# Re-timing of the gate transposes, their copy, the first output projection and the second-norm rsqrt in the cross-attention phase

A Trainium2 kernel in raw Bass, reviewed for correctness before it was run.

## The reference

~~~python
import numpy as np
import jax
import jax.numpy as jnp
def _softmax(x, axis=-1):
    return jax.nn.softmax(x, axis=axis)
def _gelu(x):
    return jax.nn.gelu(x, approximate=True)
def _silu(x):
    return jax.nn.silu(x)
def _sigmoid(x):
    return jax.nn.sigmoid(x)
def _layernorm(x, axis=-1, eps=1e-05):
    m = jnp.mean(x, axis=axis, keepdims=True)
    v = jnp.var(x, axis=axis, keepdims=True)
    return (x - m) / jnp.sqrt(v + eps)
def _scatter_add(tgt, idx, src, axis=0):
    return tgt.at[idx].add(src)
def _segment_sum(src, seg, n):
    return jax.ops.segment_sum(src, seg, n)
kernel_name = 'mk_decoder_postln_d1_seqx_r8_305cf8'
def setup_inputs(seed: int=0):
    np.random.seed(seed)
    _w = jnp.asarray
    def _rec_inputs():
        import jax
        import jax.numpy as jnp
        _rk = jax.random.key(seed)
        x = 7.22e-05 + 1 * jax.random.normal(jax.random.fold_in(_rk, 1), (2, 512, 128), jnp.float32)
        _lenS = 512 - jax.random.randint(jax.random.fold_in(_rk, 7), (2,), 0, max(1, 512 // 4) + 1, jnp.int32)
        _lenS2 = 154 - jax.random.randint(jax.random.fold_in(_rk, 8), (2,), 0, max(1, 154 // 4) + 1, jnp.int32)
        _ctx_1024P = jax.random.normal(jax.random.fold_in(_rk, 11), (2, 16, 128), jnp.float32)
        _ctx_1024c = jax.random.dirichlet(jax.random.fold_in(_rk, 511), 0.3 * jnp.ones((16,), jnp.float32), (2, 154))
        _ctx_1024t = jnp.einsum('bsk,bkd->bsd', _ctx_1024c, _ctx_1024P)
        _ctx_1024t = _ctx_1024t * jax.lax.rsqrt(jnp.mean(jnp.square(_ctx_1024t)) + 1e-12) * 0.953939
        ctx_1024 = 4.13588e-05 + 0.999923 * (_ctx_1024t + 0.3 * jax.random.normal(jax.random.fold_in(_rk, 611), (2, 154, 128), jnp.float32))
        return (x, ctx_1024)
    x, ctx_1024 = _rec_inputs()
    def _L0_attn_setup():
        import jax, jax.numpy as jnp
        import numpy as np
        EPS = 1e-06
        H = 16
        def _phi(x):
            return jax.nn.elu(x) + 1.0
        key = jax.random.key(seed)
        ks = jax.random.split(key, 6)
        B, N, D = (4, 1024, 128)
        s = 1.0 / np.sqrt(D)
        return {'x': jax.random.normal(ks[0], (B, N, D), dtype=jnp.float32), 'Wq': jax.random.normal(ks[1], (D, D), dtype=jnp.float32) * s, 'Wk': jax.random.normal(ks[2], (D, D), dtype=jnp.float32) * s, 'Wv': jax.random.normal(ks[3], (D, D), dtype=jnp.float32) * s, 'Wo': jax.random.normal(ks[4], (D, D), dtype=jnp.float32) * s, 'bo': jnp.zeros((D,), dtype=jnp.float32)}
    _L0_attn_all = _L0_attn_setup()
    _L0_attn_in = {k: v for k, v in _L0_attn_all.items() if k in ('Wq', 'Wk', 'Wv', 'Wo', 'bo')}
    del _L0_attn_all
    def _L0_xattn_setup():
        import jax, jax.numpy as jnp
        import numpy as np
        B, S, D, H = (4, 256, 128, 16)
        DEPTH = D // H
        NEG = 10000000000.0
        def _split_heads(x):
            b, s, _ = x.shape
            return x.reshape(b, s, H, DEPTH).transpose(0, 2, 1, 3)
        key = jax.random.key(seed)
        ks = jax.random.split(key, 11)
        sc = 0.02
        return {'q': jax.random.normal(ks[0], (B, S, D), jnp.float32), 'v': jax.random.normal(ks[1], (B, S, D), jnp.float32), 'k': jax.random.normal(ks[2], (B, S, D), jnp.float32), 'Wq': jax.random.normal(ks[3], (D, D), jnp.float32) * sc, 'bq': jnp.zeros((D,), jnp.float32), 'Wk': jax.random.normal(ks[4], (D, D), jnp.float32) * sc, 'bk': jnp.zeros((D,), jnp.float32), 'Wv': jax.random.normal(ks[5], (D, D), jnp.float32) * sc, 'bv': jnp.zeros((D,), jnp.float32), 'Wo': jax.random.normal(ks[6], (D, D), jnp.float32) * sc, 'bo': jnp.zeros((D,), jnp.float32), 'mask': 1}
    _L0_xattn_all = _L0_xattn_setup()
    _L0_xattn_in = {k: v for k, v in _L0_xattn_all.items() if k in ('Wq', 'bq', 'Wk', 'bk', 'Wv', 'bv', 'Wo', 'bo')}
    del _L0_xattn_all
    def _L0_ffn_setup():
        import jax, jax.numpy as jnp
        import numpy as np
        S, B, D = (128, 2, 128)
        E, TOPK = (15, 3)
        F = 128
        FS = 256
        def _uinit(k, shape, out_dim):
            std = out_dim ** (-0.5)
            return jax.random.uniform(k, shape, jnp.float32, -std, std)
        key = jax.random.key(seed)
        ks = jax.random.split(key, 10)
        return {'x': jax.random.normal(ks[0], (S, B, D), jnp.float32), 'gate_w': jax.random.normal(ks[1], (E, D), jnp.float32) * D ** (-0.5), 'fc1_w': _uinit(ks[2], (E, 2 * F, D), 2 * F), 'fc1_b': _uinit(ks[3], (E, 2 * F), 2 * F), 'geglu_mult': jnp.ones((E, F), jnp.float32), 'fc2_w': _uinit(ks[4], (E, D, F), D), 'fc2_b': _uinit(ks[5], (E, D), D), 's_fc1_w': _uinit(ks[6], (2 * FS, D), 2 * FS), 's_fc1_b': _uinit(ks[7], (2 * FS,), 2 * FS), 's_geglu_mult': jnp.ones((FS,), jnp.float32), 's_fc2_w': _uinit(ks[8], (D, FS), D), 's_fc2_b': _uinit(ks[9], (D,), D)}
    _L0_ffn_all = _L0_ffn_setup()
    _L0_ffn_in = {k: v for k, v in _L0_ffn_all.items() if k in ('gate_w', 'fc1_w', 'fc1_b', 'geglu_mult', 'fc2_w', 'fc2_b', 's_fc1_w', 's_fc1_b', 's_geglu_mult', 's_fc2_w', 's_fc2_b')}
    del _L0_ffn_all
    return {'x': x, 'ctx_1024': ctx_1024, 'L0_attn_Wq': _L0_attn_in['Wq'], 'L0_attn_Wk': _L0_attn_in['Wk'], 'L0_attn_Wv': _L0_attn_in['Wv'], 'L0_attn_Wo': _L0_attn_in['Wo'], 'L0_attn_bo': _L0_attn_in['bo'], 'L0_xattn_Wq': _L0_xattn_in['Wq'], 'L0_xattn_bq': _L0_xattn_in['bq'], 'L0_xattn_Wk': _L0_xattn_in['Wk'], 'L0_xattn_bk': _L0_xattn_in['bk'], 'L0_xattn_Wv': _L0_xattn_in['Wv'], 'L0_xattn_bv': _L0_xattn_in['bv'], 'L0_xattn_Wo': _L0_xattn_in['Wo'], 'L0_xattn_bo': _L0_xattn_in['bo'], 'L0_ffn_gate_w': _L0_ffn_in['gate_w'], 'L0_ffn_fc1_w': _L0_ffn_in['fc1_w'], 'L0_ffn_fc1_b': _L0_ffn_in['fc1_b'], 'L0_ffn_geglu_mult': _L0_ffn_in['geglu_mult'], 'L0_ffn_fc2_w': _L0_ffn_in['fc2_w'], 'L0_ffn_fc2_b': _L0_ffn_in['fc2_b'], 'L0_ffn_s_fc1_w': _L0_ffn_in['s_fc1_w'], 'L0_ffn_s_fc1_b': _L0_ffn_in['s_fc1_b'], 'L0_ffn_s_geglu_mult': _L0_ffn_in['s_geglu_mult'], 'L0_ffn_s_fc2_w': _L0_ffn_in['s_fc2_w'], 'L0_ffn_s_fc2_b': _L0_ffn_in['s_fc2_b']}
def reference(x, ctx_1024, L0_attn_Wq, L0_attn_Wk, L0_attn_Wv, L0_attn_Wo, L0_attn_bo, L0_xattn_Wq, L0_xattn_bq, L0_xattn_Wk, L0_xattn_bk, L0_xattn_Wv, L0_xattn_bv, L0_xattn_Wo, L0_xattn_bo, L0_ffn_gate_w, L0_ffn_fc1_w, L0_ffn_fc1_b, L0_ffn_geglu_mult, L0_ffn_fc2_w, L0_ffn_fc2_b, L0_ffn_s_fc1_w, L0_ffn_s_fc1_b, L0_ffn_s_geglu_mult, L0_ffn_s_fc2_w, L0_ffn_s_fc2_b):
    import jax
    import jax.numpy as jnp
    def _L0_attn_ref(x, Wq, Wk, Wv, Wo, bo):
        import jax, jax.numpy as jnp
        import numpy as np
        EPS = 1e-06
        H = 16
        def _phi(x):
            return jax.nn.elu(x) + 1.0
        B, N, D = x.shape
        d = D // H
        def proj(W):
            return (x @ W.T).reshape(B, N, H, d).transpose(0, 2, 1, 3)
        q = _phi(proj(Wq))
        k = _phi(proj(Wk))
        v = proj(Wv)
        kv = jnp.einsum('bhnd,bhne->bhde', k, v)
        numerator = jnp.einsum('bhnd,bhde->bhne', q, kv)
        k_sum = k.sum(axis=2)
        denominator = jnp.einsum('bhnd,bhd->bhn', q, k_sum)[..., None] + EPS
        out = numerator / denominator
        out = out.transpose(0, 2, 1, 3).reshape(B, N, D)
        return out @ Wo.T + bo
    def _L0_xattn_ref(q, v, k, Wq, bq, Wk, bk, Wv, bv, Wo, bo, mask):
        import jax, jax.numpy as jnp
        import numpy as np
        B, S, D, H = (4, 256, 128, 16)
        DEPTH = D // H
        NEG = 10000000000.0
        def _split_heads(x):
            b, s, _ = x.shape
            return x.reshape(b, s, H, DEPTH).transpose(0, 2, 1, 3)
        qh = _split_heads(q @ Wq + bq)
        kh = _split_heads(k @ Wk + bk)
        vh = _split_heads(v @ Wv + bv)
        scale = 1.0 / jnp.sqrt(jnp.asarray(DEPTH, jnp.float32))
        logits = jnp.einsum('bhqd,bhkd->bhqk', qh, kh) * scale
        if mask:
            nd, ns = (logits.shape[-2], logits.shape[-1])
            i = jnp.arange(nd)[:, None]
            j = jnp.arange(ns)[None, :]
            b = (i >= j - ns + nd).astype(logits.dtype)
            logits = logits * b - NEG * (1.0 - b)
        attn = jax.nn.softmax(logits, axis=-1)
        out = jnp.einsum('bhqk,bhkd->bhqd', attn, vh)
        out = out.transpose(0, 2, 1, 3).reshape(q.shape[0], -1, D)
        return out @ Wo + bo
    def _L0_ffn_ref(x, gate_w, fc1_w, fc1_b, geglu_mult, fc2_w, fc2_b, s_fc1_w, s_fc1_b, s_geglu_mult, s_fc2_w, s_fc2_b):
        import jax, jax.numpy as jnp
        import numpy as np
        S, B, D = (128, 2, 128)
        E, TOPK = (15, 3)
        F = 128
        FS = 256
        def _uinit(k, shape, out_dim):
            std = out_dim ** (-0.5)
            return jax.random.uniform(k, shape, jnp.float32, -std, std)
        s, b, d = x.shape
        xt = x.reshape(-1, d)
        T = xt.shape[0]
        logits = xt @ gate_w.T
        scores = jax.nn.softmax(logits, axis=-1)
        topk_w, topk_idx = jax.lax.top_k(scores, TOPK)
        topk_w = topk_w / (jnp.sum(topk_w, axis=-1, keepdims=True) + 1e-20)
        comb = jnp.zeros((T, E), xt.dtype).at[jnp.arange(T)[:, None], topk_idx].add(topk_w)
        h = jnp.einsum('td,efd->etf', xt, fc1_w) + fc1_b[:, None, :]
        xh, g = (h[..., :F], h[..., F:])
        a = jax.nn.gelu(g, approximate=False) * xh * geglu_mult[:, None, :]
        yexp = jnp.einsum('etf,edf->etd', a, fc2_w) + fc2_b[:, None, :]
        y = jnp.einsum('etd,te->td', yexp, comb)
        hs = xt @ s_fc1_w.T + s_fc1_b
        xs, gs = (hs[..., :FS], hs[..., FS:])
        as_ = jax.nn.gelu(gs, approximate=False) * xs * s_geglu_mult
        ys = as_ @ s_fc2_w.T + s_fc2_b
        return (y + ys).reshape(s, b, d)
    x = _layernorm(x + _L0_attn_ref(x, L0_attn_Wq, L0_attn_Wk, L0_attn_Wv, L0_attn_Wo, L0_attn_bo), axis=-1)
    x = _layernorm(x + _L0_xattn_ref(x, ctx_1024, ctx_1024, L0_xattn_Wq, L0_xattn_bq, L0_xattn_Wk, L0_xattn_bk, L0_xattn_Wv, L0_xattn_bv, L0_xattn_Wo, L0_xattn_bo, 1), axis=-1)
    x = _layernorm(x + _L0_ffn_ref(x, L0_ffn_gate_w, L0_ffn_fc1_w, L0_ffn_fc1_b, L0_ffn_geglu_mult, L0_ffn_fc2_w, L0_ffn_fc2_b, L0_ffn_s_fc1_w, L0_ffn_s_fc1_b, L0_ffn_s_geglu_mult, L0_ffn_s_fc2_w, L0_ffn_s_fc2_b), axis=-1)
    return x
_drawn_inputs = setup_inputs
def setup_inputs(seed=0):
    import zlib
    import numpy as np
    out = dict(_drawn_inputs(seed))
    spreads = {'L0_attn_bo': (0.0, 0.1),
     'L0_xattn_bq': (0.0, 2.0),
     'L0_xattn_bk': (0.0, 2.0),
     'L0_xattn_bv': (0.0, 0.352),
     'L0_xattn_bo': (0.0, 0.1),
     'L0_ffn_geglu_mult': (1.0, 0.6),
     'L0_ffn_s_geglu_mult': (1.0, 0.6)}
    factors = {'L0_attn_Wq': 3.654,
     'L0_xattn_Wq': 26.58,
     'L0_xattn_Wk': 24.8,
     'L0_ffn_fc1_b': 8.0,
     'L0_ffn_s_fc1_b': 8.0}
    for name, (base, spread) in spreads.items():
        noise = np.random.default_rng([zlib.crc32(name.encode()), seed]).standard_normal(out[name].shape)
        drawn = base * np.exp(spread * noise) if base else spread * noise
        out[name] = jnp.asarray(drawn.astype(out[name].dtype))
    for name, factor in factors.items():
        out[name] = (out[name] * factor).astype(out[name].dtype)
    return out
~~~

## The kernel before

This version passed the check below.

Parts that the change does not touch are left out, as marked.

~~~python
from contextlib import ExitStack
import concourse.bass as bass
from concourse import mybir
F32 = mybir.dt.float32
F32R = mybir.dt.float32r
BF16 = mybir.dt.bfloat16
ALU = mybir.AluOpType
ACT = mybir.ActivationFunctionType
AX = mybir.AxisListType
P = 128
D = 128
B, N = 2, 512
NT = B * N // P
TPB = N // P
H, DH = 16, 8
NS = 154
C2 = NS - P
QA = N - NS
QB0 = QA - 2 * P
QB = P - QB0
G = 4
E = 15
U = 17
LNEPS = 1e-5
EPS = 1e-6
NEG = -1e10
PAD = -3e38
SCALE = DH ** -0.5
UPL = 4
R = 4
WSPLIT = P
HK = [0,3,6,1,2,3,6,2,3,6]
XA, XB, XC, XD, XE, XF, XG, XH, XI = 5, 8, 1, 14, 0, 5, 8, 9, 1
LAG = 3
assert QB == C2 and QB0 + QB == P and U == 1 + UPL * 4
def build(nc, x, xT, ctxT, wA, boA, wqs, wks, bqs, bks, wv, bv, wo, wop, boX, gateT, w1T, b1, mult,
          w2T, b2, comb_dram, out):
    with ExitStack() as ctx:
        def sb(name, shape, dt=F32):
            return ctx.enter_context(nc.sbuf_tensor(name, shape, dt))
        def sem(name):
            return ctx.enter_context(nc.semaphore(name))
        bank = [ctx.enter_context(nc.psum_tensor(f"bank{i}", [P, 512], F32)) for i in range(8)]
        ident = sb("ident", [P, P])
        ident16 = sb("ident16", [P, P], BF16)
        identr = sb("identr", [P, P], F32R)
        headmask = sb("headmask", [P, P])
        selD = sb("selD", [P, P])
        maskf = sb("maskf", [P, 2, P])
        maskS = sb("maskS", [P, P], BF16)
        maskT = sb("maskT", [P, P], BF16)
        lomask = sb("lomask", [P, 2])
        mcol = sb("mcol", [P, 1])
        x_sb = sb("x_sb", [P, NT, D])
        xT_sb = sb("xT_sb", [P, NT * P])
        wA_sb = sb("wA_sb", [P, 4 * D])
        ctx_sb = sb("ctx_sb", [P, B * NS])
        bo_bc = sb("bo_bc", [P, 3, D])
        wqs_sb = sb("wqs_sb", [P, G, P])
        wks_sb = sb("wks_sb", [P, G, P])
        bqk_sb = sb("bqk_sb", [P, 2, G])
        wv_sb = sb("wv_sb", [P, D])
        wo_sb = sb("wo_sb", [P, D])
        wop_sb = sb("wop_sb", [P, G, D])
        gate_sb = sb("gate_sb", [P, 16])
        w1_sb = sb("w1_sb", [P, U, 2 * P])
        b1_sb = sb("b1_sb", [P, U, 2])
        mult_sb = sb("mult_sb", [P, U])
        w2_sb = sb("w2_sb", [P, U, D])
        b2_sb = sb("b2_sb", [16, D])
        ek = sb("ek", [P, 4, 2, P])
        ksb = sb("ksb", [P, NT, P])
        vsb = sb("vsb", [P, NT, P + 1])
        eq = sb("eq", [P, B, N])
        qT = sb("qT", [P, B, N])
        bd = sb("bd", [P, B, P + H])
        rden = sb("rden", [P, 4, 2, H])
        osb = sb("osb", [P, 4, 2, P])
        oT = sb("oT", [P, 2, 4, P])
        xb = sb("xb", [P, NT, D])
        y = sb("y", [P, NT, D])
        st = sb("st", [P, NT, 6])
        mv = sb("mv", [P, NT, 2])
        lnv = sb("lnv", [P, NT])
        rstd = sb("rstd", [P, NT])
        x1 = sb("x1", [P, NT, D])
        x1b = osb[:].rearrange("p i t d -> p (i t) d")
        epsc = sb("epsc", [P, 1])
        vx = sb("vx", [P, B, 2, D])
        va = sb("va", [P, B, 2, H, 32])
        mvT = sb("mvT", [P, B])
        mv_bc = sb("mv_bc", [P, B, P])
        mv_t2 = sb("mv_t2", [P, B, P])
        cb = sb("cb", [P, B, D])
        fullk = sb("fullk", [P, G, B * NS])
        fullq = fullk
        stacks = sb("stacks", [P, 2, G, B * NS], F32R)
        hisk = sb("hisk", [P, G, B * NS], F32R)
        hisq = hisk
        ks = stacks[:, 0, :, :]
# ... lines 101 to 121 left out
        LG = E + 5
# ... lines 123 to 164 left out
        S = {n: sem(n) for n in names}
        slot_filled = [[sem(f"slot_filled{s}{j}") for j in range(UPL)] for s in range(B)]
        block = ctx.enter_context(nc.Block())
        PAIRS = [(2, 3), (6, 7), (0, 1), (4, 5)]
        POS = {t: 2 * i + j for i, pr in enumerate(PAIRS) for j, t in enumerate(pr)}
        NUMBANK = [4, 5, 0, 1]
        KSTBANK = [7, 2, 3, 6]
        WOBANK = [6, 7]
        ORDER2 = [0, 1, 4, 5, 2, 3, 6, 7]
        HALF = [ORDER2[0:4], ORDER2[4:8]]
        X2BANK = [7, 7]
        WOXBANK = [1, 5]
        OUTBANK = [4, 5]
        WALK = [(0, 7, False), (7, 15, True), (15, 22, False), (22, 30, True), (30, 2 * U, False)]
# ... lines 179 to 243 left out
        def _(pe):
# ... lines 245 to 316 left out
            for b in range(B):
                mm(bank[7][:, b:b + 1], vx[:, b, 0, :], mcol[:], start=True, stop=False)
                i = mm(bank[7][:, b:b + 1], vx[0:C2, b, 1, :], mcol[0:C2, :], start=False, stop=True)
            i.then_inc(S["mean_mm"], 1)
            o_transposes(1)
# ... lines 322 to 348 left out
            def scores(n):
# ... lines 350 to 354 left out
                for j in range(2):
                    v, g = slot(2 * c + j)
                    rows = slice(32 * v, 32 * v + 32)
                    mm(bk[:, j * NS:(j + 1) * NS], qs[rows, g, q0 + QB:q0 + NS], ks[rows, g, q0:q0 + NS],
                       start=(j == 0), stop=False, skip_group_check=True, tile_position=(32 * v, 0))
                for j in range(2):
                    v, g = slot(2 * c + j)
                    rows = slice(32 * v, 32 * v + 32)
                    b0 = 2 * NS + j * C2
                    mm(bk[0:QB, b0:b0 + C2], qs[rows, g, q0:q0 + QB], ks[rows, g, q0:q0 + C2],
                       start=False, stop=False, skip_group_check=True, tile_position=(32 * v, 0))
                mm(bk[0:QB, 2 * NS:2 * NS + 2 * C2].rearrange("p (h n) -> p h n", h=2), ident16[0:QB, 0:QB],
                   maskS[0:QB, 0:C2].unsqueeze(1).broadcast_to([QB, 2, C2]), start=False, stop=False, skip_group_check=True)
                mm(bk[:, 0:2 * NS].rearrange("p (h n) -> p h n", h=2)[:, :, C2:NS], ident16[:],
                   maskS[:].unsqueeze(1).broadcast_to([P, 2, P]), start=False, stop=True, skip_group_check=True)\
                    .then_inc(S["s_mm"], 1)
            def max_transposes(b):
# ... lines 372 to 380 left out
            def scores_T(n):
# ... lines 382 to 387 left out
                for j in range(2):
                    v, g = slot(2 * c + j)
                    rows = slice(32 * v, 32 * v + 32)
                    mm(bk[:, j * NS:(j + 1) * NS], ks[rows, g, q0:q0 + P], qs[rows, g, q0:q0 + NS],
                       start=(j == 0), stop=False, skip_group_check=True, tile_position=(32 * v, 0))
                for j in range(2):
                    v, g = slot(2 * c + j)
                    rows = slice(32 * v, 32 * v + 32)
                    b0 = 2 * NS + j * C2
                    mm(bk[0:C2, b0:b0 + C2], ks[rows, g, q0 + P:q0 + NS], qs[rows, g, q0 + P:q0 + NS],
                       start=False, stop=False, skip_group_check=True, tile_position=(32 * v, 0))
                mm(bk[0:C2, 2 * NS:2 * NS + 2 * C2].rearrange("p (h n) -> p h n", h=2), ident16[0:C2, 0:C2],
                   maskT[0:C2, 0:C2].unsqueeze(1).broadcast_to([C2, 2, C2]), start=False, stop=False, skip_group_check=True)
                mm(bk[:, 0:2 * NS].rearrange("p (h n) -> p h n", h=2)[:, :, 0:P], ident16[:],
                   maskT[:].unsqueeze(1).broadcast_to([P, 2, P]), start=False, stop=True, skip_group_check=True)\
                    .then_inc(S["sT_mm"], 1)
            def pv(b, u):
# ... lines 405 to 409 left out
                for w in range(G):
                    k = G * u + w
                    mm(o[32 * w:32 * w + 32, :], va[:, b, 0, k, :], pT1[:, b, k, :], start=(u % 2 == 0), stop=False,
                       skip_group_check=True, tile_position=(0, 32 * w))
                for w in range(G):
                    k = G * u + w
                    r = mm(o[32 * w:32 * w + 32, P:NS], va[0:C2, b, 1, k, :], pT2[0:C2, b, k, :], start=False, stop=True,
                           skip_group_check=True, tile_position=(0, 32 * w))
                r.then_inc(S["pv_mm"], 1)
# ... lines 419 to 427 left out
            def wo_x(b):
                pe.wait_ge(S["on_ready"], 2 * (b + 1))
                pe.wait_ge(S["ld_wop"], 16)
                pe.wait_ge(S["m_ready"], 32)
                if b:
                    pe.wait_ge(S["oraw_ready"], 4)
                for j in range(2):
                    o = bank[WOXBANK[b]][:, j * P:(j + 1) * P]
                    if j == 0:
                        mm(o, mv_t2[:, b, :], wo_sb[:], start=True, stop=False)
                    for u in range(G):
                        r = mm(o, on[:, b, u, j * P:(j + 1) * P], wop_sb[:, u, :], start=(u == 0 and j == 1),
                               stop=(u == G - 1))
                r.then_inc(S["wox_mm"], 1)
            def x2_transposes(s, part):
                if s:
                    pe.wait_ge(S["rln_ready"], 4)
                for c in (2 * part, 2 * part + 1):
                    pe.wait_ge(S["x2_ready"], 4 * s + c + 1)
                    r = nc.tensor.transpose(bank[X2BANK[s]][:, c * P:(c + 1) * P], x2[:, HALF[s][c], :], ident[:])
                if part:
                    r.then_inc(S["x2T_mm"], 1)
            def router(s):
                pe.wait_ge(S["x2hi_ready"], s + 1)
                pe.wait_ge(S["x2lo_ready"], s + 1)
                pe.wait_ge(S["g_lo"], 1)
                if s:
                    pe.wait_ge(S["rln_ready"], 4)
                for c in range(TPB):
                    o = bank[6][:, c * 16:(c + 1) * 16]
                    q = slice(c * P, (c + 1) * P)
                    mm(o, x2hi[:, s, q], ghi[:], start=True, stop=False)
                    mm(o, x2hi[:, s, q], glo[:], start=False, stop=False)
                    r = mm(o, x2lo[:, s, q], ghi[:], start=False, stop=True)
                r.then_inc(S["lg_mm"], 1)
            def comb_transposes(s):
                pe.wait_ge(S["comb_ready"], s + 1)
                if s == 0:
                    pe.wait_ge(S["qm_ready"], 4)
                for c in range(TPB):
                    r = nc.tensor.transpose(bank[7][0:16, c * P:(c + 1) * P], comb[:, s * TPB + c, :], ident[:])
                r.then_inc(S["cT_mm"], 1)
            for n in range(9):
                scores(n)
            max_transposes(0)
            scores(9)
            for c in range(8):
                scores_T(c)
                if c < 6:
                    scores(10 + c)
                if c >= 3 and c % 2:
                    pv(0, (c - 3) // 2)
                if c == XA:
                    pe.wait_ge(S["qm_ready"], 2)
                    x2_transposes(0, 0)
                    x2_transposes(0, 1)
                if c == XB:
                    router(0)
            if XB == 8:
                router(0)
            max_transposes(1)
            for c in range(8):
                scores_T(8 + c)
                if c == XC:
                    comb_transposes(0)
                if c == 1:
                    pv(0, 3)
                if c == 3:
                    den_bc(0)
                if c == 6:
                    wo_x(0)
                if c >= 3 and c % 2:
                    pv(1, (c - 3) // 2)
            pv(1, 3)
            den_bc(1)
            def fc1(n, s, r):
                pe.wait_ge(S["w1hi_ready"], n + 1)
                pe.wait_ge(S["w1lo_ready"], n + 1)
                pe.wait_ge(S["w1glo_ready"], n + 1)
                for part, (c, signal) in enumerate(((slice(P, 2 * P), "g_mm"), (slice(0, P), "h_mm"))):
                    bk = bank[2 * part + r % 2]
                    if r >= 2:
                        pe.wait_ge(S["gelu_done" if part == 0 else "a_ready"], n - 1)
                    mm(bk[:], w1hi[:, r % R, c], x2hi[:, s, :], start=True, stop=False)
                    mm(bk[:], w1hi[:, r % R, c], x2lo[:, s, :], start=False, stop=False)
                    mm(bk[:], w1lo[:, r % R, c], x2hi[:, s, :], start=False, stop=True).then_inc(S[signal], 1)
            def fc2(n, s, r, last=False):
                pe.wait_ge(S["w2lo_ready"], n + 1)
                pe.wait_ge(S["alo_ready"], n + 1)
                o = bank[OUTBANK[s]][:]
                mm(o, w2hi[:, r % R, :], ahi[:, r % R, :], start=False, stop=False, skip_group_check=True)
                mm(o, w2hi[:, r % R, :], alo[:, r % R, :], start=False, stop=False, skip_group_check=True)
                i = mm(o, w2lo[:, r % R, :], ahi[:, r % R, :], start=False, stop=last, skip_group_check=True)
                i.then_inc(S["fc2_mm"], 1)
            def residual(s):
                mm(bank[OUTBANK[s]][:], identr[:], x2hi[:, s, :], start=True, stop=False, skip_group_check=True)
                mm(bank[OUTBANK[s]][:], identr[:], x2lo[:, s, :], start=False, stop=False, skip_group_check=True)
            def gated_bias(s):
                pe.wait_ge(S["cT_ready"], s + 1)
                pe.wait_ge(S["ld_small"], 48)
                mm(bank[OUTBANK[s]][:], b2_sb[:], combT[:, s, :], start=False, stop=False, skip_group_check=True)
            def y_transposes(s):
                pe.wait_ge(S[f"yT{s}_ready"], 1)
                for k in range(TPB):
                    r = nc.tensor.transpose(bank[6 + s][:, k * P:(k + 1) * P], yT[:, s, k * P:(k + 1) * P], ident[:])
                r.then_inc(S["yt_mm"], 1)
            def ffn_item(n, s, u, r):
                if isinstance(n, int) and n % U == 0 and n:
                    pe.wait_ge(S["y2_ready"], 2)
                    residual(1)
                    gated_bias(1)
                fc1(n, s, r)
                if r >= LAG:
                    m, ms, _ = back(n, s, u, LAG)
                    fc2(m, ms, r - LAG, last=isinstance(m, int) and m == U - 1)
            def attended_x2():
                x2_transposes(1, 0)
                x2_transposes(1, 1)
            pe.wait_ge(S["c_ident16"], 2)
            residual(0)
            gated_bias(0)
            pe.wait_ge(S["p_ready"], 32)
            pe.wait_ge(S["y2_ready"], 1)
            walk(pe, ffn_item, PE_AFTER(wo_x, attended_x2, router, comb_transposes, y_transposes))
            for m in range(2 * U - LAG, 2 * U):
                fc2(m, 1, m, last=(m == 2 * U - 1))
            y_transposes(1)
        @block.gpsimd
        def _(pool):
            pool.memset(vsb[:, :, P:P + 1], 1.0).then_inc(S["c_misc"], 1)
            pool.memset(mcol[:], 1.0 / NS).then_inc(S["c_misc"], 1)
            pool.memset(epsc[:], LNEPS).then_inc(S["c_misc"], 1)
            pool.memset(headmask[:], 1.0).then_inc(S["c_headmask"], 1)
            pool.memset(ident[:], 0.0).then_inc(S["c_zero"], 1)
            pool.wait_ge(S["c_headmask"], 1)
            hm = headmask[:].rearrange("p (h d) -> p h d", d=DH)
            pool.affine_select(out=hm, in_=hm, compare_op=ALU.is_ge, fill=0.0, base=0,
# ... lines 565 to 643 left out
        def _(dve):
# ... lines 645 to 767 left out
            def second_norm(tiles, n0):
                stats(lambda t: y2[:, t, :], st2, mv2, tiles, n0, "st2_done", "mv2_ready")
            def second_apply(tiles, n):
                dve.wait_ge(S["rstd2_ready"], n)
                apply(x2, lambda t: y2[:, t, :], mv2, rstd2, tiles, "x2_ready")
# ... lines 773 to 784 left out
            def o_normalise(b):
                dve.wait_ge(S["c_on0"], 1)
                for hf in range(2):
                    dve.wait_ge(S["rdx_ready"], 2 * b + hf + 1)
                    dve.tensor_tensor(on[:, b, 2 * hf:2 * hf + 2, QB0:2 * P], oraw[:, b, 2 * hf:2 * hf + 2, :],
                                      rdx[:, b, 2 * hf:2 * hf + 2, :], mul_).then_inc(S["on_ready"], 1)
            def attended(b, apply_=True):
                dve.wait_ge(S["wox_mm"], b + 1)
                dve.wait_ge(S["x1b_ready"], 2 * b + 2)
# ... lines 794 to 796 left out
                second_norm((t, t + 1), 4 + 2 * b)
                if apply_:
                    second_apply((t, t + 1), 2 + b)
            def x2_split(b):
                dve.wait_ge(S["x2hi_ready"], b + 1)
                dve.tensor_tensor(x2lo[:, b, :], bank[X2BANK[b]][:], x2hi[:, b, :].bitcast(F32), sub_).then_inc(S["x2lo_ready"], 1)
            def gates_logits(b):
                T = slice(b * TPB, (b + 1) * TPB)
                dve.wait_ge(S["lg_mm"], b + 1)
                dve.wait_ge(S["c_lg0"], 2)
                dve.tensor_copy(lg[:, T, 0:E], bank[6][:, 0:TPB * 16].rearrange("p (t e) -> p t e", e=16)[:, :, 0:E])                    .then_inc(S["lg_ready"], 1)
            def gates(b):
                T = slice(b * TPB, (b + 1) * TPB)
                dve.wait_ge(S["lg_ready"], b + 1)
                for t in range(b * TPB, (b + 1) * TPB):
                    dve.max(top[:, t, :], lg[:, t, 0:E]).then_inc(S["top_ready"], 1)
                dve.wait_ge(S["top_ready"], TPB * (b + 1))
                dve.tensor_copy(vals[:, T, 0:3], top[:, T, 0:3]).then_inc(S["vals_ready"], 1)
                dve.tensor_tensor(dl[:, T, :], lg[:, T, 0:E], top[:, T, 0:1].broadcast_to([P, TPB, E]), sub_).then_inc(S["dl_ready"], 1)
                dve.wait_ge(S["vals_ready"], b + 1)
                for t in range(b * TPB, (b + 1) * TPB):
                    dve.match_replace(rep[:, t, :], vals[:, t, :], lg[:, t, :], PAD).then_inc(S["rep_ready"], 1)
                dve.wait_ge(S["rep_ready"], TPB * (b + 1))
                dve.tensor_tensor(sel[:, T, :], rep[:, T, 0:E], lg[:, T, 0:E], ALU.not_equal).then_inc(S["sel_ready"], 1)
                dve.wait_ge(S["el_ready"], b + 1)
                dve.wait_ge(S["sel_ready"], b + 1)
                dve.tensor_tensor(em[:, T, :], el[:, T, :], sel[:, T, :], mul_).then_inc(S["em_ready"], 1)
                dve.tensor_reduce(zs[:, T], el[:, T, :], AX.X, add_).then_inc(S["zs_ready"], 1)
                dve.wait_ge(S["em_ready"], b + 1)
                dve.tensor_reduce(s3[:, T], em[:, T, :], AX.X, add_).then_inc(S["s3_ready"], 1)
                dve.wait_ge(S["s3_ready"], b + 1)
                dve.wait_ge(S["zs_ready"], b + 1)
                dve.scalar_tensor_tensor(out=dn[:, T], in0=zs[:, T], scalar=1e-20, in1=s3[:, T], op0=mul_, op1=add_)                    .then_inc(S["dn_ready"], 1)
                dve.wait_ge(S["dn_ready"], b + 1)
                dve.reciprocal(rd[:, T], dn[:, T]).then_inc(S["rd_ready"], 1)
                dve.wait_ge(S["rd_ready"], b + 1)
                dve.wait_ge(S["c_comb0"], 1)
                dve.tensor_tensor(comb[:, T, 0:E], em[:, T, :], rd[:, T].unsqueeze(2).broadcast_to([P, TPB, E]), mul_)                    .then_inc(S["comb_ready"], 1)
            for n in range(8):
                maxima(n)
                if n == 4:
                    dve.wait_ge(S["ld_gate"], 16)
                    dve.wait_ge(S["c_gate0"], 1)
                    dve.tensor_copy(ghi[:], gate_sb[:]).then_inc(S["g_hi"], 1)
                    dve.wait_ge(S["g_hi"], 1)
                    dve.tensor_tensor(glo[:], gate_sb[:], ghi[:].bitcast(F32), sub_).then_inc(S["g_lo"], 1)
                    dve.tensor_copy(identr[:], ident[:]).then_inc(S["c_ident16"], 1)
            maxima_split(0, 0)
            maxima(8)
            maxima_split(0, 1)
            for n in range(9, 16):
                maxima(n)
                if n == 9:
                    dve.wait_ge(S["y2a_ready"], 4)
                    second_norm((0, 1, 4, 5), 0)
                if n == 10:
                    second_apply((0, 1, 4, 5), 1)
                if n == XD:
                    x2_split(0)
            maxima_split(1, 0)
            if XE == 0:
                gates_logits(0)
            maxima_split(1, 1)
            if XE == 1:
                gates_logits(0)
            gates(0)
            dve.wait_ge(S["ld_small"], 48)
            dve.wait_ge(S["ld_w1"], 16)
            dve.wait_ge(S["ld_w2"], 16)
            b1g_stage(0, 0, 0)
            b1g_stage(1, 1, 1)
            for n in range(R):
                w1glo_stage(n, n, n)
                w2lo_stage(n, n, n)
            o_normalise(0)
            attended(0)
            o_normalise(1)
            def act_product(n, u, r):
                dve.wait_ge(S["gc_ready"], n + 1)
                dve.wait_ge(S["h_mm"], n + 1)
                if r >= 2:
                    dve.wait_ge(S["alo_ready"], n - 1)
                dve.scalar_tensor_tensor(out=a[:, r % 2, :], in0=bank[2 + r % 2][:],
                                         scalar=b1_sb[:, bass.ds(u, 1), 0:1].rearrange("p a b -> p (a b)"),
                                         in1=gl[:, r % 2, :], op0=add_, op1=mul_).then_inc(S["a_ready"], 1)
            def act_lo(n, r):
                dve.wait_ge(S["ahi_ready"], n + 1)
                dve.tensor_tensor(alo[:, r % R, :], a[:, r % 2, :], ahi[:, r % R, :].bitcast(F32), sub_)\
                    .then_inc(S["alo_ready"], 1)
            def dve_item(n, s, u, r):
                static = isinstance(n, int)
                if r >= 1:
                    m, _, mu = back(n, s, u, 1)
                    act_product(m, mu, r - 1)
                if r >= 2:
                    m, _, mu = back(n, s, u, 2)
                    act_lo(m, r - 2)
                if r >= 2:
                    m, _, mu = back(n, s, u, 2)
                    if r - 2 >= R:
                        w2lo_stage(m, mu, r - 2)
                    if not static or n + 2 < 2 * U:
                        m, _, mu = back(n, s, u, -2)
                        w1glo_stage(m, mu, r + 2)
                        dve.wait_ge(S["gelu_done"], n - 1)
                if not static or n + 2 < 2 * U:
                    m, _, mu = back(n, s, u, -2)
                    b1g_stage(m, mu, r + 2)
            def third_norm(b):
                dve.wait_ge(S["yt_mm"], b + 1)
                T = range(b * TPB, (b + 1) * TPB)
                src = lambda t: bank[6 + t // TPB][:, (t % TPB) * P:(t % TPB + 1) * P]
                stats(src, st3, mv3, T, 4 * b, "st3_done", "mv3_ready")
            def third_apply(b):
                T = range(b * TPB, (b + 1) * TPB)
                src = lambda t: bank[6 + t // TPB][:, (t % TPB) * P:(t % TPB + 1) * P]
                dve.wait_ge(S["rstd3_ready"], b + 1)
                apply(res, src, mv3, rstd3, T, "res_ready")
            walk(dve, dve_item, hooks((HK[3], lambda: attended(1, apply_=False)), (HK[4], lambda: second_apply((6, 7), 3)),
                                      (HK[5], lambda: x2_split(1)), (HK[6], lambda: (gates_logits(1), gates(1))), (21, lambda: third_norm(0))))
            n = 2 * U - 1
            act_lo(n - 1, n - 1)
            w2lo_stage(n - 1, U - 2, n - 1)
            w2lo_stage(n, U - 1, n)
            act_product(n, U - 1, n)
            act_lo(n, n)
            third_apply(0)
            third_norm(1)
            third_apply(1)
        @block.scalar
        def _(act):
            def A(out, in_, f, **kw):
                return nc.scalar.activation(out, in_, f, **kw)
            act.preload_act_table_set("natural_log_exp_and_others")
            for b in range(B):
                act.dma_start(xT_sb[:, b * N:(b + 1) * N], xT[:, b * N:(b + 1) * N]).then_inc(S[f"ld_xT{b}"], 16)
            for i in range(4):
                o = bank[i][:].rearrange("p (t n) -> p t n", t=2)
                act.wait_ge(S["kv_mm"], i + 1)
                A(ek[:, i, :, :], o[:, :, 0:P], ACT.Exp).then_inc(S["ek_done"], 1)
                A(vsb[:, 2 * i:2 * i + 2, 0:P], o[:, :, P:2 * P], ACT.Copy).then_inc(S["v_ready"], 1)
            for b in range(B):
                act.wait_ge(S["q_mm"], b + 1)
                A(eq[:, b, :], bank[4 + b][:], ACT.Exp).then_inc(S["eq_done"], 1)
            def rsqrt(mv_view, ln_view, rs_view, n, names):
# ... lines 942 to 959 left out
            act.wait_ge(S["lomask_ready"], 2)
            for g in range(G):
                act.wait_ge(S["qst_full"], g + 1)
                A(hisq[:, g, :], fullq[:, g, :], ACT.Copy, scale=lomask[:, 0:1]).then_inc(S["qst_his"], 1)
            def probabilities(n):
                b, c = divmod(n, 8)
                bk = bank[2 + n % 2]
                act.wait_ge(S["sT_mm"], n + 1)
                A(pT1[:, b, 2 * c:2 * c + 2, :], bk[:, 0:2 * NS].rearrange("p (h n) -> p h n", h=2), ACT.Exp).then_inc(S["p_ready"], 1)
                A(pT2[0:C2, b, 2 * c:2 * c + 2, :], bk[0:C2, 2 * NS:2 * NS + 2 * C2].rearrange("p (h n) -> p h n", h=2), ACT.Exp)                    .then_inc(S["p_ready"], 1)
            def o_copy(b, hf):
                act.wait_ge(S["pv_mm"], 4 * b + 2 * hf + 2)
                A(oraw[:, b, 2 * hf:2 * hf + 2, :], bank[4 + hf][:, 0:2 * NS].rearrange("p (u n) -> p u n", u=2), ACT.Copy)                    .then_inc(S["oraw_ready"], 1)
            def attended_rsqrt(b):
                t = slice(b * TPB + 2, b * TPB + 4)
                act.wait_ge(S["mv2_ready"], 6 + 2 * b)
                rsqrt(mv2[:, t, 1], lnv2[:, t], rstd2[:, t], 2 + b, ("lnv2_done", "rstd2_ready"))
            def x2_hi(b):
                act.wait_ge(S["x2T_mm"], b + 1)
                A(x2hi[:, b, :], bank[X2BANK[b]][:], ACT.Copy).then_inc(S["x2hi_ready"], 1)
            def gate_exp(b):
                T = slice(b * TPB, (b + 1) * TPB)
                act.wait_ge(S["dl_ready"], b + 1)
                A(el[:, T, :], dl[:, T, :], ACT.Exp).then_inc(S["el_ready"], 1)
            def comb_copy(s):
                act.wait_ge(S["cT_mm"], s + 1)
                A(combT[:, s, :], bank[7][0:16, :], ACT.Copy).then_inc(S["cT_ready"], 1)
            def den_inverse(b):
                for hf in range(2):
                    act.wait_ge(S["db_mm"], 2 * b + hf + 1)
                    if b == 0:
                        act.wait_ge(S["qs_ready"], G)
                    A(rdx[:, b, 2 * hf:2 * hf + 2, :], bank[6 + hf][:, 0:2 * NS].rearrange("p (u n) -> p u n", u=2), ACT.Ln)\
                        .then_inc(S["rln_ready"], 1)
                for hf in range(2):
                    act.wait_ge(S["rln_ready"], 2 * b + hf + 1)
                    A(rdx[:, b, 2 * hf:2 * hf + 2, :], rdx[:, b, 2 * hf:2 * hf + 2, :], ACT.Exp, scale=-1.0)\
                        .then_inc(S["rdx_ready"], 1)
            def w1hi_stage(u, r):
                A(w1hi[:, r % R, :], w1_sb[:, bass.ds(u, 1), :].rearrange("p a n -> p (a n)"), ACT.Copy).then_inc(S["w1hi_ready"], 1)
            def w2hi_stage(u, r):
                A(w2hi[:, r % R, :], w2_sb[:, bass.ds(u, 1), :].rearrange("p a n -> p (a n)"), ACT.Copy,
                  scale=mult_sb[:, bass.ds(u, 1)]).then_inc(S["w2hi_ready"], 1)
            for n in range(16):
                probabilities(n)
                if n == XI:
                    act.wait_ge(S["mv2_ready"], 4)
                    rsqrt(var_of(mv2, 0), tiles_of(lnv2, 0), tiles_of(rstd2, 0), 1, ("lnv2_done", "rstd2_ready"))
                if n == XF:
                    x2_hi(0)
                if n == XG:
                    gate_exp(0)
                if n == XH:
                    comb_copy(0)
                if n == 7:
                    o_copy(0, 0)
                if n == 7:
                    act.wait_ge(S["ld_w1"], 16)
                    act.wait_ge(S["ld_w2"], 16)
                    act.wait_ge(S["ld_small"], 48)
                    for r in range(R):
                        w1hi_stage(r, r)
                        w2hi_stage(r, r)
                if n == 9:
                    o_copy(0, 1)
                if n == 11:
                    den_inverse(0)
                if n == 14:
                    attended_rsqrt(0)
            o_copy(1, 0)
            o_copy(1, 1)
            den_inverse(1)
            def gelu(n, r):
                act.wait_ge(S["g_mm"], n + 1)
                act.wait_ge(S["b1g_ready"], n + 1)
                A(gl[:, r % 2, :], bank[r % 2][:], ACT.Gelu, bias=b1g[:, r % R:r % R + 1]).then_inc(S["gelu_done"], 1)
            def act_hi(n, r):
                act.wait_ge(S["a_ready"], n + 1)
                if r >= R:
                    act.wait_ge(S["fc2_mm"], n - R + 1)
                A(ahi[:, r % R, :], a[:, r % 2, :], ACT.Copy).then_inc(S["ahi_ready"], 1)
            def act_item(n, s, u, r):
                if r >= 2:
                    m, _, mu = back(n, s, u, 2)
                    act_hi(m, r - 2)
                    if r - 2 >= R:
                        w2hi_stage(mu, r - 2)
                gelu(n, r)
                if r >= 2 and (not isinstance(n, int) or n + 2 < 2 * U):
                    _, _, mu = back(n, s, u, -2)
                    w1hi_stage(mu, r + 2)
            def with_exp_table(step):
                act.preload_act_table_set("natural_log_exp_and_others")
                step()
                act.preload_act_table_set("gelu_and_others")
            def yT_copy():
                act.wait_ge(S["fc2_mm"], U)
                A(yT[:, 0, :], bank[OUTBANK[0]][:], ACT.Copy).then_inc(S["yT0_ready"], 1)
            def third_rsqrt(b):
                t = slice(b * TPB, (b + 1) * TPB)
                act.wait_ge(S["mv3_ready"], 4 * b + 4)
                rsqrt(mv3[:, t, 1], lnv3[:, t], rstd3[:, t], b + 1, ("lnv3_done", "rstd3_ready"))
            def comb_copy_store():
                comb_copy(1)
                act.wait_ge(S["cT_ready"], 2)
                act.dma_start(comb_dram[:, 1, :], combT[0:E, 1, :]).then_inc(S["comb_stored1"], 16)
            act.preload_act_table_set("gelu_and_others")
            walk(act, act_item, hooks((HK[7], lambda: with_exp_table(lambda: attended_rsqrt(1))), (HK[8], lambda: x2_hi(1)),
                                      (HK[9], lambda: with_exp_table(lambda: gate_exp(1))), (15, comb_copy_store),
                                      (20, yT_copy)))
            m = 2 * U - 1
            act_hi(m - 1, m - 1)
            w2hi_stage(U - 2, m - 1)
            w2hi_stage(U - 1, m)
            act.preload_act_table_set("natural_log_exp_and_others")
            act_hi(m, m)
            third_rsqrt(0)
            act.wait_ge(S["fc2_mm"], 2 * U)
            A(yT[:, 1, :], bank[OUTBANK[1]][:], ACT.Copy).then_inc(S["yT1_ready"], 1)
            third_rsqrt(1)
def kernel(**inputs):
    import numpy as np
    import concourse.bacc as bacc
    from concourse.bass_utils import run_bass_kernel_spmd as run
    I = {k: np.asarray(v) for k, v in inputs.items()}
    c = np.ascontiguousarray
    def stacked(w, last):
        w = w.reshape(w.shape[:-1] + (G, G, 1, DH))
        w = np.concatenate([w, w, w, np.broadcast_to(np.asarray(last, w.dtype), w.shape)], axis=-2)
        return w.reshape(w.shape[:-4] + (G, P))
    none, ones = np.zeros(DH), np.arange(DH) < 2
    wq, wk = I["L0_xattn_Wq"], I["L0_xattn_Wk"]
    wo = I["L0_xattn_Wo"]
    wop = np.zeros((G, 32, G, D), wo.dtype)
    wop[:, 0:DH, :, :] = wo.reshape(G, G, DH, D).transpose(0, 2, 1, 3)
    f1, s1 = I["L0_ffn_fc1_w"], I["L0_ffn_s_fc1_w"]
    s1 = s1.reshape(2, 2, P, D).transpose(1, 0, 2, 3).reshape(2, 2 * P, D)
    sb1 = I["L0_ffn_s_fc1_b"].reshape(2, 2, P).transpose(1, 0, 2)
    f2, s2 = I["L0_ffn_fc2_w"], I["L0_ffn_s_fc2_w"]
    s2 = s2.reshape(D, 2, P).transpose(1, 0, 2)
# ... lines 1100 to 1120 left out
    }
    nc = bacc.Bacc("TRN2", target_bir_lowering=False, num_devices=1)
    args = {n: nc.dram_tensor(n + "_d", v.shape, mybir.dt.from_np(v.dtype), kind="ExternalInput").ap() for n, v in arrays.items()}
    comb_dram = nc.dram_tensor("comb_d", (E, B, N), F32, kind="Internal").ap()
    out = nc.dram_tensor("out_d", (B, N, D), F32, kind="ExternalOutput").ap()
# ... lines 1126 to 1129 left out
~~~

## The change

The change moves side work later in the second cross-attention loop so that no engine waits on a slow producer. On TensorE the combine-weight transposes go from trip 1 to trip 3 (`XC`) and the first output projection from trip 6 to trip 7 (`XJ`). ScalarE copies the transposed weights at n = 12 (`XH`) and takes the batch-0 rsqrt after `den_inverse(1)` (`XK`). VectorE runs `o_normalise(1)` before the batch-0 `second_apply`, so it need not stall on that rsqrt.

~~~diff
--- before.py
+++ after.py
@@ -29,9 +29,9 @@
 UPL = 4
 R = 4
 WSPLIT = P
 HK = [0,3,6,1,2,3,6,2,3,6]
-XA, XB, XC, XD, XE, XF, XG, XH, XI = 5, 8, 1, 14, 0, 5, 8, 9, 1
+XA, XB, XC, XD, XE, XF, XG, XH, XI, XJ, XK = 5, 8, 3, 14, 0, 5, 8, 12, 1, 7, 17
 LAG = 3
 assert QB == C2 and QB0 + QB == P and U == 1 + UPL * 4
 def build(nc, x, xT, ctxT, wA, boA, wqs, wks, bqs, bks, wv, bv, wo, wop, boX, gateT, w1T, b1, mult,
           w2T, b2, comb_dram, out):
@@ -493,9 +493,9 @@
                 if c == 1:
                     pv(0, 3)
                 if c == 3:
                     den_bc(0)
-                if c == 6:
+                if c == XJ:
                     wo_x(0)
                 if c >= 3 and c % 2:
                     pv(1, (c - 3) // 2)
             pv(1, 3)
@@ -868,10 +868,14 @@
             for n in range(R):
                 w1glo_stage(n, n, n)
                 w2lo_stage(n, n, n)
             o_normalise(0)
-            attended(0)
+            attended(0, apply_=False)
+            if XK < 17:
+                second_apply((2, 3), 2)
             o_normalise(1)
+            if XK == 17:
+                second_apply((2, 3), 2)
             def act_product(n, u, r):
                 dve.wait_ge(S["gc_ready"], n + 1)
                 dve.wait_ge(S["h_mm"], n + 1)
                 if r >= 2:
@@ -1023,13 +1027,17 @@
                 if n == 9:
                     o_copy(0, 1)
                 if n == 11:
                     den_inverse(0)
-                if n == 14:
+                if n == XK:
                     attended_rsqrt(0)
             o_copy(1, 0)
             o_copy(1, 1)
+            if XK == 16:
+                attended_rsqrt(0)
             den_inverse(1)
+            if XK == 17:
+                attended_rsqrt(0)
             def gelu(n, r):
                 act.wait_ge(S["g_mm"], n + 1)
                 act.wait_ge(S["b1g_ready"], n + 1)
                 A(gl[:, r % 2, :], bank[r % 2][:], ACT.Gelu, bias=b1g[:, r % R:r % R + 1]).then_inc(S["gelu_done"], 1)
~~~

## The check

The check is the build for the chip, then a run in the instruction-level simulator with its race detector on. The run must end, and the outputs must be finite and agree with the reference within bounds. The ways it can end:

A. it passes
B. a data race: two accesses to the same memory (SBUF, PSUM or DRAM) that nothing orders, a PSUM bank conflict among them
C. a semaphore race: a wait that different increments can meet, or an increment or clear that is not ordered with a wait and can change what the wait sees
D. deadlock or hang: instructions wait on each other for ever, whether the build finds the cycle, the simulator stops, or the run times out
E. NaN or inf turns up in an output or on the way
F. wrong values: finite, but they differ from the reference by more than the check allows
G. a read of memory that was never written or still holds another tile's data, or an access out of bounds
H. the build refuses the kernel: no space, an operand or instruction that the hardware rules do not allow, or a check of the builder such as low-precision accumulation
I. the chip stops the program with an error

## The review, before the run

**Bank 7: comb transposes, denominators and their readers (highest risk).** Two producers on TensorE share this bank.
- `comb_transposes(0)` writes `bank[7][0:16, c * P:(c + 1) * P]`, which is all 512 columns of partitions 0–15.
- `den_bc(0)` is not shown. Its reader `den_inverse` takes `bank[6 + hf][:, 0:2 * NS]` after `db_mm >= 2 * b + hf + 1`, so the second half goes to bank 7, columns 0–307.

The regions overlap, so `comb_copy(0)` must read the bank between the two writes.

TensorE order after the change, at c == 3: `scores_T(11)`, then `comb_transposes(0)` (`if c == XC` stands first), then `den_bc(0)`, then `pv(1, 0)`.

ScalarE order after the change: at n == 11 `probabilities(11)` then `den_inverse(0)`, which waits for `db_mm` 1 and 2. Only at n == 12, after `probabilities(12)`, comes `comb_copy(0)`, the sole source of `cT_ready` 1.

TensorE therefore fills bank 7 in the order comb, den, while ScalarE drains it in the order den, comb. There are two cases for the hidden `den_bc`:
- It holds its bank-7 write until `cT_ready >= 1`. TensorE then waits for `comb_copy(0)`. ScalarE stands in `den_inverse(0)` waiting for `db_mm` 2 (or 1), ahead of that copy in its own queue. Neither can move.
- It has no such wait. `den_bc(0)` overwrites columns 0–307, and `comb_copy(0)` then copies denominators into `combT`. ScalarE has already waited on `db_mm`, so these accesses are ordered. That gives wrong gates rather than a race.

The old values were safe either way. With `XH` = 9 the copy stood before `o_copy(0, 1)` and `den_inverse(0)` on ScalarE, and `XC` = 1 put the transposes well ahead of `den_bc(0)`.

The neighbouring code writes out its PSUM reuse waits: `qm_ready` 4 in `comb_transposes`, `rln_ready` 4 in `router` and `x2_transposes`, `oraw_ready` 4 in `wo_x`. A `cT_ready` wait in `den_bc` is therefore the likelier case.

**Bank 6.** `router(0)` output is read by `gates_logits(0)`. `comb_transposes(0)` waits on `comb_ready` 1, later in the same VectorE chain, and still precedes `den_bc(0)`. Safe.

**scores_T and probabilities.** Banks 2/3 alternate. `scores_T(11)` needs only the bank freed by `probabilities(9)`, so TensorE reaches c == 3. `o_copy(0, 1)` at n == 9 needs `pv_mm` 4, given by `pv(0, 3)` at c == 1. Safe.

**wo_x(0) at c == 7.** It needs `on_ready` 2 from `o_normalise(0)`, which needs `rdx_ready` 2 from n == 11. `scores_T(15)` is already issued, so `probabilities(15)` does not depend on it. Bank 1 is free through `m_ready` 32. The later fc1 use of bank 1 follows `y2_ready` 1. No cycle of its own.

**attended_rsqrt(0) after den_inverse(1).**
- It runs exactly once: n never reaches 17, and only the `XK == 17` branch fires.
- `mv2_ready` 6 is 4 from the first norm plus 2 from `attended(0, apply_=False)`.
- `den_inverse(1)` needs `den_bc(1)`, which does not need this rsqrt.
- It still runs before the gelu table preload.

**VectorE reorder.** `o_normalise(1)` needs `rdx_ready` 4, produced before the moved rsqrt on ScalarE. `second_apply((2, 3), 2)` then needs `rstd2_ready` 2. It also runs once, since `XK < 17` is false. `x2_ready` still counts tiles 2, 3 as 5, 6, matching `4 * s + c + 1`. Safe.

**Shapes, dtypes, space, numerics.** No operand, tile or instruction kind changes, so nothing new for the build to refuse and no new unwritten read.

The least trusted place is `XH` = 12 against `den_inverse(0)` at n == 11, with `XC` = 3 on the other side.

Chances: A 4%, B 4%, C 1%, D 64%, E 2%, F 23%, G 1%, H 0.5%, I 0.5%.

Forecast: D.

## The result

The version deadlocked.

~~~text
DeadlockException: Deadlock detected!
simulate(): machine quiescent with 11 timeline(s) still parked — deadlock:
  core 0 I-1325: parked on SemWait { wait: SyncWait { sync_type: semaphore, id: 190, ant_name: Some("pv_mm"), wait_mode: sem_ge_imm, wait_value: Some(8), wait_reg: None }, receive_overhead_ns: 8 }
  core 0 I-1885: parked on SemWait { wait: SyncWait { sync_type: semaphore, id: 193, ant_name: Some("rdx_ready"), wait_mode: sem_ge_imm, wait_value: Some(1), wait_reg: None }, receive_overhead_ns: 7 }
  core 0 I-1887: parked on DeviceAcquire { device: Engine { engine: DVE, component: WAIT_STAGE }, role: OTHER, parts: DeviceParts { mask: 65535, mode: 0 } }
  core 0 I-1889: parked on DeviceAcquire { device: Engine { engine: DVE, component: WAIT_STAGE }, role: OTHER, parts: DeviceParts { mask: 65535, mode: 0 } }
  core 0 I-2708: parked on SemWait { wait: SyncWait { sync_type: semaphore, id: 192, ant_name: Some("db_mm"), wait_mode: sem_ge_imm, wait_value: Some(1), wait_reg: None }, receive_overhead_ns: 4 }
  core 0 I-602: parked on DeviceAcquire { device: Engine { engine: PE, component: WAIT_STAGE }, role: OTHER, parts: DeviceParts { mask: 65535, mode: 0 } }
  core 0 I-602: parked on SemWait { wait: SyncWait { sync_type: semaphore, id: 222, ant_name: Some("cT_ready"), wait_mode: sem_ge_imm, wait_value: Some(1), wait_reg: None }, receive_overhead_ns: 29 }
  core 0 I-604: parked on DeviceAcquire { device: Engine { engine: PE, component: WAIT_STAGE }, role: OTHER, parts: DeviceParts { mask: 65535, mode: 0 } }
  core 0 I-72: parked on SemWait { wait: SyncWait { sync_type: semaphore, id: 222, ant_name: Some("cT_ready"), wait_mode: sem_ge_imm, wait_value: Some(1), wait_reg: None }, receive_overhead_ns: 0 }
  Core 0: PE waits for ACT, ACT waits for PE.
  The program has branches, so an instruction said to be still to come may never run.
  Core 0: PE is stuck at I-602 (Matmult, kernel.py:426): cT_ready (Sem222) is 0 and must be >= 1. ACT I-2721 (Activation, kernel.py:933) would add 1, but comes 8 instructions after I-2708, where ACT is stuck; 1 more instruction would add to it.
  Core 0: ACT is stuck at I-2708 (EventSemaphore, just before kernel.py:933): db_mm (Sem192) is 0 and must be >= 1. PE I-602 (Matmult, kernel.py:426) would add 1, but PE is stuck at it; 3 more instructions would add to it.
  Core 0: PL is stuck at I-1325 (EventSemaphore, just before kernel.py:626): pv_mm (Sem190) is 4 and must be >= 8. PE I-616 (Matmult, kernel.py:416) would add 1, but comes 11 instructions after I-602, where PE is stuck; 3 more instructions would add to it.
[cut]
~~~

## The repair

A later version passed the same check. Against the failing version:

~~~diff
--- before.py
+++ after.py
@@ -24,19 +24,19 @@
 LNEPS = 1e-5
 EPS = 1e-6
 NEG = -1e10
 PAD = -3e38
 SCALE = DH ** -0.5
 UPL = 4
 R = 4
 WSPLIT = P
 HK = [0,3,6,1,2,3,6,2,3,6]
-XA, XB, XC, XD, XE, XF, XG, XH, XI, XJ, XK = 5, 8, 3, 14, 0, 5, 8, 12, 1, 7, 17
+XA, XB, XC, XD, XE, XF, XG, XH, XI, XJ, XK = 5, 8, 3, 14, 0, 5, 8, 11, 1, 7, 15
 LAG = 3
 assert QB == C2 and QB0 + QB == P and U == 1 + UPL * 4
 def build(nc, x, xT, ctxT, wA, boA, wqs, wks, bqs, bks, wv, bv, wo, wop, boX, gateT, w1T, b1, mult,
           w2T, b2, comb_dram, out):
     with ExitStack() as ctx:
         def sb(name, shape, dt=F32):
             return ctx.enter_context(nc.sbuf_tensor(name, shape, dt))
         def sem(name):
             return ctx.enter_context(nc.semaphore(name))
~~~

## Why

**The fault** is a circular wait between TensorE and ScalarE, made by setting `XH` to 12. `XH` places `comb_copy(0)` on ScalarE. That copy is the only source of the first `cT_ready` increment.

**TensorE, in code order at c == 3.** `scores_T(11)` is issued, then `comb_transposes(0)`, then `den_bc(0)`, then `pv(1, 0)`. The body of `den_bc` is left out above, but the tool shows its wait. I-602 at `kernel.py:426` needs `cT_ready` >= 1 and would add 1 to `db_mm`.

`db_mm` is 0 and "3 more instructions would add to it". That makes four in all, and `den_inverse` waits for two per batch (`2 * b + hf + 1`). So I-602 is the first signalling matmul of `den_bc(0)`.

**ScalarE, in code order.** At n == 11 it issues `probabilities(11)`, then `den_inverse(0)`, whose first line waits for `db_mm` >= 1. This is I-2708. Only after that come `probabilities(12)` and `comb_copy(0)` at n == 12. I-2721 is the first that would add to `cT_ready`, so it is that copy.

**The cycle.** ScalarE, at `den_inverse(0)`, waits for TensorE's `den_bc(0)`. TensorE, at `den_bc(0)`, waits for ScalarE's `comb_copy(0)`, which stands later in ScalarE's own order.

**The other parked instructions** follow from this:
- `pv_mm` is 4, which is `pv(0, 0)` to `pv(0, 3)`. The waiter for 8 needs the four `pv(1, u)` that stand behind `den_bc(0)`.
- `rdx_ready` >= 1 is the first `rdx_ready` wait of `o_normalise(0)` on VectorE, after its wait for `c_on0`. It hangs on `den_inverse(0)`.
- I-72 also waits for `cT_ready`; the text does not name its engine.

**The repair.** `XH` = 11 removes the cycle. Within a ScalarE trip, `if n == XH:` stands above `if n == 11: den_inverse(0)`. The order becomes `probabilities(11)`, `comb_copy(0)`, `den_inverse(0)`.

`probabilities(11)` needs `scores_T(11)`, and the copy needs `comb_transposes(0)`. Both stand before `den_bc(0)` on TensorE. ScalarE then raises `cT_ready`, `den_bc(0)` runs and `db_mm` rises. This is a cure and does not silence the check: the repair changes no wait.

**Lines with nothing to do with it.** `XC` = 3 and `XJ` = 7 stay in the passing version. With `XC` = 1 and `XH` = 12 the same cycle would stand, since `den_bc(0)` still needs `comb_copy(0)`, which still stands behind `den_inverse(0)` in ScalarE's order (not run).

`XK` 17 to 15 moves `attended_rsqrt(0)` back into the loop at n == 15 and puts `second_apply((2, 3), 2)` before `o_normalise(1)`. Both places for the rsqrt come after I-2708, so `XK` is no part of the cycle. `XH` = 11 with `XK` = 17 should be enough (not run).

**Not settled.** The evidence does not show the text of `den_bc`, or the reason for its `cT_ready` wait. Reuse of bank 7 is the likely reason, since the comb transposes write `bank[7]` and `den_inverse` reads `bank[6 + hf]`. No run separates `XH` from `XK` in the repair.

## On a chip

The program would hang on a chip too: each of the two engines waits on a semaphore whose next increment belongs to an instruction of the other that cannot yet run, and nothing outside the pair raises it. This rests on the code and the tool's cycle, and on the Trainium skill: its page "PSUM — Partial Sum Buffer" gives ScalarE a strict FIFO queue and has matmuls start in program order, and its page "Debugging Trainium Hangs" lists unsatisfiable semaphore waits as a cause of hangs.

## The review in hindsight

The review forecast D and named the cycle that the tool reported. The deciding step was writing both engines' orders for the shared bank side by side: "TensorE therefore fills bank 7 in the order comb, den, while ScalarE drains it in the order den, comb." It then allowed for the hidden body of `den_bc` with two cases and preferred the wait, because neighbouring functions write out such waits. The run confirmed that case, with `db_mm` >= 1 as the ScalarE side.

One point is loose. The least trusted place was given as `XH` = 12 "with `XC` = 3 on the other side". `XC` is not needed: comb before den on TensorE holds for `XC` = 1 as for 3, because trip 1 comes before trip 3, and within trip 3 `if c == XC` stands above `if c == 3`. The review's own sentence on the old values shows this, and the repair keeps `XC` at 3.

Its checks of `XJ` agree with the passing version, which keeps `XJ` = 7. Its check of `XK` = 17 was neither confirmed nor contradicted: the failing run stopped earlier and the repair changed that value.

## What to carry to other kernels

When a change moves work by trip number, list for each pair of engines the order in which one produces and the order in which the other consumes, and look for a swap. Here moving one ScalarE copy from before `den_inverse(0)` to after it closed a circle, although no wait or increment was altered. Where two actions fall in the same trip, the order of the `if` lines decides: `XH` = 11 avoids this cycle because its test stands above the one for `den_inverse(0)`.
